# A change to a kernel

A Trainium2 kernel in raw Bass. Each change is traced through the code before it is run; then its result is given, and at the end why.

## The inputs

The reference program's inputs, by name, type and shape:

~~~text
x: float32 [128, 64, 384]
adj: float32 [128, 64, 64]
L0_gnn_W_left: float32 [2, 384, 384]
L0_gnn_W_right: float32 [2, 384, 384]
L0_gnn_W_lin: float32 [2, 384, 384]
L0_gnn_b_lin: float32 [2, 384]
L0_gnn_ln_a: float32 [2, 384]
L0_gnn_ln_b: float32 [2, 384]
L1_gnn_Wl: float32 [2, 384, 384]
L1_gnn_bl: float32 [2, 384]
L1_gnn_Ws: float32 [2, 384, 384]
L1_gnn_bs: float32 [2, 384]
L1_gnn_Wr: float32 [2, 384, 384]
L1_gnn_br: float32 [2, 384]
L1_gnn_ln_w: float32 [2, 384]
L1_gnn_ln_b: float32 [2, 384]
~~~

## The kernel

This version passes the check below. Parts that the changes do not touch are left out, as marked.

~~~python
from contextlib import ExitStack
import numpy as np
import concourse.bass as bass
from concourse import mybir
ALU = mybir.AluOpType
ACT = mybir.ActivationFunctionType
AX = mybir.AxisListType
F32 = mybir.dt.float32
F32R = mybir.dt.float32r
BF16 = mybir.dt.bfloat16
P = 128
NT = 4
TOK = NT * P
STREAMS = 2
UNITS = 4
# ... lines 16 to 35 left out
class Shared:
    def __init__(self, nc, ctx, H, layers):
        self.H = H
        self.KO = KO = H // P
        self.HC = H + 2
        def sb(name, shape, dt=F32):
            return ctx.enter_context(nc.sbuf_tensor("b_" + name, shape, dt))
# ... lines 43 to 51 left out
        self.bias = sb("bias", [P, 3, layers, H])
# ... lines 53 to 58 left out
        self.turn = [ctx.enter_context(nc.psum_tensor(f"b_turn{n}", [P, 512], F32)) for n in range(2)]
        self.work = [ctx.enter_context(nc.psum_tensor(f"b_work{n}", [P, 512], F32)) for n in range(RING)]
        self.score_ps = ctx.enter_context(nc.psum_tensor("b_score_ps", [P, NT, 2, P], F32))
        self.stored = [ctx.enter_context(nc.semaphore(f"b_stored{s}")) for s in range(STREAMS)]
        self.turned, self.turn_read, self.ht_ready, self.score_full = (
            ctx.enter_context(nc.semaphore("b_" + n)) for n in ("turned", "turn_read", "ht_ready", "score_full"))
        self.eye_ready, self.part_set = (ctx.enter_context(nc.semaphore("b_" + n)) for n in ("eye_ready", "part_set"))
        self.folded, self.next_split, self.next_small, self.bank_free = (
            ctx.enter_context(nc.semaphore("b_" + n)) for n in ("folded", "next_split", "next_small", "bank_free"))
# ... lines 68 to 83 left out
def gated_layers(nc, ctx, sh, x, x_t, adj, adj_t, w_left, w_right, w_lin_t, b_lin, ln_a, ln_b, table, x1,
                 next_w, next_b, next_ln_w, next_ln_b):
    H, KO, HC = sh.H, sh.KO, sh.HC
    const, w_hi, w_lo, x_in, a_tr = sh.const, sh.w_hi, sh.w_lo, sh.x_in, sh.a_tr
    z, turn, score_ps, stored = sh.z, sh.turn, sh.score_ps, sh.stored
    ht_hi, ht_lo = ([h[:, :, half, :] for h in sh.ht] for half in range(2))
    LAYERS = w_left.shape[0]
    B = x.shape[0]
    PASSES = B * x.shape[1] // (TOK * STREAMS)
# ... lines 93 to 99 left out
    x1_v = x1.rearrange("(i s t p) h -> i s p t h", s=STREAMS, t=NT, p=P)
# ... lines 101 to 103 left out
    with ExitStack() as overlaid:
        def late(name, shape, dt=F32):
            return ctx.enter_context(nc.sbuf_tensor("g_" + name, shape, dt))
        def sb(name, shape, dt=F32):
            return overlaid.enter_context(nc.sbuf_tensor("g_" + name, shape, dt))
        def sem(name):
            return ctx.enter_context(nc.semaphore("g_" + name))
        gain_f = late("gain_f", [P, KO])
        shift_f = late("shift_f", [P, KO])
# ... lines 113 to 119 stand in the diff
        sigma = late("sigma", [P, NT])
        denom = late("denom", [P, NT])
        rstd = late("rstd", [P, NT])
        fstats = late("fstats", [P, NT, 6])
        fmv = late("fmv", [P, NT, 2])
        offset = late("offset", [P, NT])
        foffset = [late(f"foffset{s}", [P, NT]) for s in range(STREAMS)]
        fvar = late("fvar", [P, NT])
        frstd = [late(f"frstd{s}", [P, NT]) for s in range(STREAMS)]
# ... lines 129 to 135 stand in the diff
        qv_lo = sb("qv_lo", [P, KO * 2 * TOK], F32R)
        v_full = sb("v_full", [P, NT, H])
        score_l = sb("score_l", [P, NT, P])
# ... lines 139 to 151 left out
        stage = [b[:, 0:KO, 0:H] for b in (v_full, z[0], z[1], x_res[0], x_res[1], z[0])]
# ... lines 153 to 160 left out
        res_loaded = [sem(f"res_loaded{s}") for s in range(STREAMS)]
# ... lines 162 to 172 left out
        offset_ready, foffset_ready = sem("offset_ready"), sem("foffset_ready")
        gained, scaled, summed, fstats_ready = sem("gained"), sem("scaled"), sem("summed"), sem("fstats_ready")
        fmean_ready, fvar_ready, frstd_ready, x1_ready = sem("fmean_ready"), sem("fvar_ready"), sem("frstd_ready"), sem("x1_ready")
# ... lines 176 to 185 left out
        def sync_program(sp):
# ... lines 187 to 216 left out
            def one_pass(i, last):
                for s in range(STREAMS):
                    wait(sp, summed, i * (STREAMS * NT) + (s + 1 - STREAMS) * NT)
                    sp.dma_start(x_res[s][:], x_v[i, s]).then_inc(res_loaded[s], 16)
# ... lines 221 to 223 left out
                    else:
                        sp.wait_ge(stored[s], 16 * 2)
# ... lines 226 to 238 left out
            def store_x1(i, s):
                sp.wait_ge(x1_ready, i * (STREAMS * NT) + NT * (s + 1))
                sp.dma_start(x1_v[i, s], z[s][:, :, 0:H]).then_inc(stored[s], 16)
# ... lines 242 to 249 left out
            def next_tables():
                for m in range(3):
                    sp.dma_start(sh.bias[:, m], next_b[m].partition_broadcast(P)).then_inc(next_small, 16)
# ... lines 253 to 258 left out
            one_pass(0, False)
            next_weights(0)
            next_weights(1)
            next_tables()
            with sp.Fori(1, PASSES - 1) as i:
# ... lines 264 to 270 stand in the diff
                s = unit - STREAMS
                pe.wait_ge(z_ready, i * (STREAMS * NT) + NT * (s + 1))
# ... lines 273 to 280 left out
            def query(i, unit, j):
                layer, s = divmod(unit % UNITS, STREAMS)
                d, m = divmod(j, KO)
                pe.wait_ge((x_split, ht_ready)[layer], (i * STREAMS + unit // UNITS * STREAMS + s + 1) * KO)
                pe.wait_ge((first_split, second_split)[layer], d + 1)
                bank = work_bank(i, query_use(unit, j))
                pairs = [(w[:, layer, d, k, m * P:(m + 1) * P], h[s][:, k, :])
# ... lines 288 to 303 left out
            def value(i, unit, t, uses=1):
                layer, s = divmod(unit % UNITS, STREAMS)
                pe.wait_ge((first_split, second_split)[layer], 3)
# ... lines 307 to 321 left out
            def next_scores():
                pe.wait_ge(sh.ht_ready, KO)
                pe.wait_ge(score_ready, nth(PASSES - 1, UNITS - 1, 1, 0))
                symmetric_scores(pe, sh, 0)
            def one_pass(i, last):
# ... lines 327 to 354 left out
        def scalar_program(act):
            def weight_hi(n):
                act.wait_ge(stage_in[n], 16)
                nc.scalar.activation(weight_halves[n][0], stage[n], ACT.Copy).then_inc(upper_split, 1)
# ... lines 359 to 366 left out
            def turn_out(i, unit, k):
# ... lines 368 to 371 left out
                else:
                    act.wait_ge(turned, (i * STREAMS + s) * KO + k + 1)
                    for out in (ht_full[:, k, :], ht_hi[s][:, k, :]):
                        op = nc.scalar.activation(out, turn[(s * KO + k) % 2][:], ACT.Relu,
                                                  bias=shift_f[:, k:k + 1], scale=gain_f[:, k:k + 1])
# ... lines 377 to 391 left out
            def contexts_out(i, unit):
                layer, s = divmod(unit % UNITS, STREAMS)
                if layer == 0:
                    act.wait_ge(stored[s], 16 * (i + unit // UNITS + 1))
                for t in range(NT):
                    use = context_use(unit, t)
                    act.wait_ge(work_full, used(i, use))
                    nc.scalar.activation(z[s][:, t, :], work[use % RING][:, 0:HC], ACT.Copy).then_inc(ctx_ready, 1)
            def final_normalise(i, s, tiles=NT):
                act.wait_ge(foffset_ready, i * STREAMS + s + 1)
                for t in range(tiles):
                    nc.scalar.activation(z[s][:, t, 0:H], z[s][:, t, 0:H], ACT.Identity, scale=frstd[s][:, t:t + 1],
                                         bias=foffset[s][:, t:t + 1]).then_inc(x1_ready, 1)
            def normalise(i, s):
                act.wait_ge(offset_ready, i * STREAMS + s + 1)
                for t in range(NT):
                    nc.scalar.activation(z[s][:, t, 0:H], z[s][:, t, 0:H], ACT.Identity, scale=rstd[:, t:t + 1],
                                         bias=offset[:, t:t + 1]).then_inc(z_ready, 1)
            def up_to_contexts(i, unit, last):
                more = not (last and unit == UNITS - 1)
                if more and layer_of(unit + 1) == 1:
                    for k in range(KO):
                        turn_out(i, unit + 1, k)
                if not more:
                    next_turn_out(0)
                    next_turn_out(1)
                    next_turn_out(2)
                exponentials(i, unit)
                value_hi(i, unit, 0)
                value_hi(i, unit, 1)
                probabilities_hi(i, unit)
                value_hi(i, unit, 2)
                value_hi(i, unit, 3)
                if more:
                    query_hi(i, unit + 1, 0)
                    contexts_out(i, unit)
            def one_pass(i, last):
                for unit in range(UNITS):
# ... lines 430 to 437 left out
                    if more:
# ... lines 439 to 445 left out
                        up_to_contexts(i, unit + 1, last)
                    if unit >= STREAMS and not last:
                        final_normalise(i, unit - STREAMS)
            for k in range(KO):
                turn_out(0, 0, k)
            weight_hi(0)
            weight_hi(1)
            weight_hi(2)
            query_hi(0, 0, 0)
            for j in range(1, QB):
                query_hi(0, 0, j)
                if j < 4:
                    weight_hi(j + 2)
# ... lines 459 to 461 left out
            up_to_contexts(0, 0, False)
            act.wait_ge(const_in, 16)
            nc.scalar.activation(sh.eye_r[:], eye, ACT.Copy).then_inc(sh.eye_ready, 1)
            with act.Fori(0, PASSES - 1) as i:
                one_pass(i, False)
            one_pass(PASSES - 1, True)
# ... lines 468 to 474 stand in the diff
                pool.wait_ge(upper_split, n + 1)
                hi, lo = weight_halves[n]
                nc.gpsimd.tensor_tensor(lo, stage[n], hi.bitcast(F32), ALU.subtract).then_inc(second_split, 1)
# ... lines 478 to 504 left out
            def final_roots(i, s):
                pool.wait_ge(fvar_ready, i * STREAMS + s + 1)
                nc.gpsimd.tensor_tensor(frstd[s][:], fvar[:], powers[:, 1, :], ALU.pow).then_inc(frstd_ready, 1)
            def one_pass(i, last):
                for unit in range(UNITS):
                    layer, s = divmod(unit, STREAMS)
# ... lines 511 to 533 left out
            nc.gpsimd.memset(powers[:, 0, 0:2], 0.5).then_inc(stored[0], 16)
            nc.gpsimd.memset(powers[:, 0, 2:NT], 0.5).then_inc(stored[1], 16)
# ... lines 536 to 555 left out
        def vector_program(dve):
            def weight_lo(n):
                dve.wait_ge(upper_split, n + 1)
                hi, lo = weight_halves[n]
                nc.vector.tensor_tensor(lo, stage[n], hi.bitcast(F32), ALU.subtract).then_inc(first_split, 1)
# ... lines 561 to 581 left out
            def query_lo(i, unit, j):
                d, m = divmod(j, KO)
                dve.wait_ge(q_hi_ready, nth(i, unit, QB, j))
                bank = work[query_use(unit, j) % RING][:].rearrange("p (t i) -> p t i", t=NT)
                op = nc.vector.tensor_tensor(q_lo[:, m, :, d, :], bank, q_hi[:, m, :, d, :].bitcast(F32),
                                             ALU.subtract)
                op.then_inc(work_free, 1)
# ... lines 589 to 611 left out
            def context_stats(i, unit, t, more=True):
                dve.wait_ge(ctx_ready, nth(i, unit, NT, t))
                nc.vector.bn_stats(stats[:, t, :], work[context_use(unit, t) % RING][:, 0:H])\
                    .then_inc(work_free if more else sh.bank_free, 1)
            def variances(i, unit, more=True):
                layer, s = divmod(unit, STREAMS)
# ... lines 618 to 628 left out
            def deviations(i, unit):
                layer = unit // STREAMS
# ... lines 631 to 638 left out
            def gain_and_shift(i, s, t):
                nc.vector.scalar_tensor_tensor(z[s][:, t, 0:H], z[s][:, t, 0:H], mv[:, t, 0:1], gain[:],
                                               ALU.subtract, ALU.mult).then_inc(gained, 1)
                dve.wait_ge(gained, i * (STREAMS * NT) + s * NT + t + 1)
                nc.vector.scalar_tensor_tensor(z[s][:, t, 0:H], z[s][:, t, 0:H], rstd[:, t:t + 1], shift[:],
                                               ALU.mult, ALU.add).then_inc(scaled, 1)
            def add_residual(i, s, tiles=range(NT)):
                dve.wait_ge(res_loaded[s], 16 * (i + 1))
                for t in tiles:
                    dve.wait_ge(scaled, i * (STREAMS * NT) + s * NT + t + 1)
                    nc.vector.scalar_tensor_tensor(z[s][:, t, 0:H], z[s][:, t, 0:H], 0.0, x_res[s][:, t, :],
                                                   ALU.max, ALU.add).then_inc(summed, 1)
            def final_stats(i, s, t):
                dve.wait_ge(summed, i * (STREAMS * NT) + s * NT + t + 1)
                nc.vector.bn_stats(fstats[:, t, :], z[s][:, t, 0:H]).then_inc(fstats_ready, 1)
            def final_var(i, s):
                dve.wait_ge(fstats_ready, i * (STREAMS * NT) + (s + 1) * NT)
                nc.vector.memset(fvar[:], 1e-5)
                for t in range(NT):
                    op = nc.vector.bn_aggr(fmv[:, t, :], fstats[:, t, :])
                op.then_inc(fmean_ready, 1)
                dve.wait_ge(fmean_ready, i * STREAMS + s + 1)
                nc.vector.tensor_tensor(fvar[:], fvar[:], fmv[:, :, 1], ALU.add).then_inc(fvar_ready, 1)
            def final_offset(i, s):
                dve.wait_ge(frstd_ready, i * STREAMS + s + 1)
                nc.vector.scalar_tensor_tensor(foffset[s][:], fmv[:, :, 0], -1.0, frstd[s][:], ALU.mult, ALU.mult)\
                    .then_inc(foffset_ready, 1)
            def one_pass(i, last):
                for unit in range(UNITS):
                    more = not (last and unit == UNITS - 1)
                    layer, s = divmod(unit, STREAMS)
                    if more:
                        variances(i, unit)
                        deviations(i, unit)
                        for j in range(1, QB):
                            query_lo(i, unit + 1, j)
                            if last and unit == UNITS - 2 and j == QB - 2:
                                next_flip(0)
                                next_flip(1)
                            if layer == 1 and j in (2, 3):
                                gain_and_shift(i, s, j - 2)
                        if layer == 1:
                            gain_and_shift(i, s, 2)
                            gain_and_shift(i, s, 3)
                        up_to_contexts(i, unit + 1, last, s if layer == 1 else None)
            def up_to_contexts(i, unit, last, s):
# ... lines 685 to 691 left out
                if s is not None and more:
                    add_residual(i, s)
# ... lines 694 to 701 left out
                biased_value(i, unit, 1)
                probabilities(i, unit)
                biased_value(i, unit, 2)
# ... lines 705 to 724 stand in the diff
                first_x_lo(k)
            weight_lo(0)
            weight_lo(1)
            query_lo(0, 0, 0)
            weight_lo(2)
            for j in range(1, QB):
                query_lo(0, 0, j)
            dve.wait_ge(bias_in, 16 * 5)
            up_to_contexts(0, 0, False, None)
            with dve.Fori(0, PASSES - 1) as i:
                one_pass(i, False)
            one_pass(PASSES - 1, True)
            end = PASSES - 1, STREAMS - 1
            class Tail:
                @staticmethod
                def variances():
                    variances(PASSES - 1, UNITS - 1, more=False)
                @staticmethod
                def deviations():
                    deviations(PASSES - 1, UNITS - 1)
                @staticmethod
# ... lines 746 to 761 stand in the diff
    H, KO, HC = sh.H, sh.KO, sh.HC
    const, w_hi, w_lo, x_in, a_tr = sh.const, sh.w_hi, sh.w_lo, sh.x_in, sh.a_tr
    bias, gain_f, shift_f, gain, shift = sh.bias, sh.gain_f, sh.shift_f, sh.gain, sh.shift
    x_loaded, adj_loaded = sh.x_loaded, sh.adj_loaded
    ht, z, turn, score_ps, stored = sh.ht, sh.z, sh.turn, sh.score_ps, sh.stored
# ... lines 767 to 770 left out
    PASSES = x1.shape[0] // (TOK * STREAMS)
# ... lines 772 to 782 left out
    gated_sync, gated_tensor, gated_scalar, gated_gpsimd, gated_vector = gated
    with ExitStack() as block_ctx:
        def sb(name, shape, dt=F32):
            return ctx.enter_context(nc.sbuf_tensor("s_" + name, shape, dt))
        def sem(name):
            return ctx.enter_context(nc.semaphore("s_" + name))
        keep = [[sb(f"keep{s}{n}", [P, NT, P]) for n in range(3)] for s in range(STREAMS)]
        x_res = [sb(f"x_res{s}", [P, NT, H]) for s in range(STREAMS)]
# ... lines 791 to 802 left out
        fstats = sb("fstats", [P, NT, 6])
# ... lines 804 to 809 left out
        foffset = [sb(f"foffset{s}", [P, NT]) for s in range(STREAMS)]
        fvar = sb("fvar", [P, NT])
        frstd = [sb(f"frstd{s}", [P, NT]) for s in range(STREAMS)]
# ... lines 813 to 835 left out
        offset_ready, foffset_ready = sem("offset_ready"), sem("foffset_ready")
        normed, gained, scaled, summed, fstats_ready = sem("normed"), sem("gained"), sem("scaled"), sem("summed"), sem("fstats_ready")
# ... lines 838 to 841 left out
        before = [16 * (PASSES + 1) for _ in range(STREAMS)]
# ... lines 843 to 848 left out
        stage = [b[:, 0:KO, 0:H] for b in (x_res[0], x_res[1], x_res[0])]
        block = block_ctx.enter_context(nc.Block())
        @block.sync
        def _(sp):
            store_last = gated_sync(sp)
# ... lines 854 to 858 left out
            def load_adj(i, s):
                for b in range(2):
# ... lines 861 to 874 stand in the diff
                    if not last:
                        sp.wait_ge(turned, nth(i, s, KO, KO - 1))
                        load_x(i + 1, s)
                for s in range(STREAMS):
# ... lines 879 to 884 stand in the diff
                        sp.dma_start(out_v[i, s][:, 0:half], z[s][:, 0:half, 0:H]).then_inc(stored[s], 16)
                        sp.wait_ge(last_ready, half)
                        sp.dma_start(out_v[i, s][:, half:], z[s][:, half:, 0:H]).then_inc(stored[s], 16)
# ... lines 888 to 894 stand in the diff
            for s in range(STREAMS):
                sp.wait_ge(stored[s], before[s] + 16 * (PASSES + s))
        @block.tensor
        def _(pe):
# ... lines 899 to 931 left out
            def values(i, unit, j):
                layer, s = divmod(unit, STREAMS)
# ... lines 934 to 957 left out
            def one_pass(i, last):
# ... lines 959 to 985 left out
        def _(act):
            gated_contexts_out, gated_normalise = gated_scalar(act)
            def weight_hi(n):
                act.wait_ge(stage_in[n], 16)
                nc.scalar.activation(w_hi[:, 1, n], stage[n], ACT.Copy).then_inc(upper_split, 1)
            def turn_out(i, unit, k):
                layer, s = divmod(unit % UNITS, STREAMS)
# ... lines 993 to 997 left out
                if layer == 1:
                    for out_ in (ht_hi[s][:, k, :], bank[:]):
                        op = nc.scalar.activation(out_, bank[:], ACT.Relu, bias=shift_f[:, k:k + 1],
                                                  scale=gain_f[:, k:k + 1])
# ... lines 1002 to 1008 left out
            def exponentials(i, unit):
                if layer_of(unit) == 0:
                    act.wait_ge(folded, nth(i, unit, 1, 0))
                    nc.scalar.activation(raw[0], score_ps[:, :, 0, :], ACT.Exp, scale=SCALE).then_inc(exp_ready, 1)
# ... lines 1013 to 1034 left out
            def final_normalise(i, s, tiles=NT):
                act.wait_ge(foffset_ready, i * STREAMS + s + 1)
                for t in range(tiles):
                    nc.scalar.activation(z[s][:, t, 0:H], z[s][:, t, 0:H], ACT.Identity, scale=frstd[s][:, t:t + 1],
                                         bias=foffset[s][:, t:t + 1]).then_inc(out_ready, 1)
            def normalise(i, unit, tiles):
                layer, s = divmod(unit, STREAMS)
                act.wait_ge(offset_ready, nth(i, unit, 1, 0))
                for t in tiles:
                    nc.scalar.activation(z[s][:, t, 0:H], z[s][:, t, 0:H], ACT.Identity, scale=rstd[:, t:t + 1],
                                         bias=offset[:, t:t + 1]).then_inc((z_ready, normed)[layer], 1)
# ... lines 1046 to 1053 left out
            def second_half(i, unit, more, tail):
# ... lines 1055 to 1059 left out
                if flip_next:
                    turn_out(i, unit + 1, 0)
                value_hi(i, unit, 7)
# ... lines 1063 to 1070 stand in the diff
                value_hi(i, unit, 9)
# ... lines 1072 to 1081 stand in the diff
                    if more:
                        first_half(i, unit + 1)
                        seed(i, unit + 1, 6)
                        normalise(i, unit, (0, 1))
                        value_hi(i, unit + 1, 3)
# ... lines 1087 to 1093 stand in the diff
                        final_normalise(i, unit - STREAMS, tiles=NT if more else NT // 2)
            act.wait_ge(sh.part_set, 1)
            act.wait_ge(sh.next_small, 16 * 7)
# ... lines 1097 to 1101 left out
            seed(0, 0, 3)
            probabilities_hi(0, 0)
            value_hi(0, 0, 0)
# ... lines 1105 to 1115 stand in the diff
            value_hi(0, 0, 7)
            seed(0, 0, 10)
            turn_out(0, 1, 1)
            value_hi(0, 0, 9)
# ... lines 1120 to 1125 stand in the diff
                one_pass(i, False)
            one_pass(PASSES - 1, True)
        @block.gpsimd
        def _(pool):
            gated_roots, gated_final_roots = gated_gpsimd(pool)
            def weight_lo(n):
                pool.wait_ge(upper_split, n + 1)
                for k in range(KO):
                    op = nc.gpsimd.tensor_tensor(w_lo[:, 1, n, k], stage[n][:, k], w_hi[:, 1, n, k].bitcast(F32),
                                                 ALU.subtract)
                op.then_inc(split, 1)
            def masks(i, s, first=False):
                pool.wait_ge(adj_loaded[s], 32 * (i + 1))
                if not first:
# ... lines 1140 to 1154 left out
            def final_roots(i, s):
                pool.wait_ge(fvar_ready, i * STREAMS + s + 1)
                nc.gpsimd.tensor_tensor(frstd[s][:], fvar[:], power[:], ALU.pow).then_inc(frstd_ready, 1)
            def gain_and_shift(i, s, t):
                done = i * (STREAMS * NT) + s * NT + t + 1
                pool.wait_ge(normed, done)
                nc.gpsimd.tensor_tensor(z[s][:, t, 0:H], z[s][:, t, 0:H], gain[:], ALU.mult).then_inc(gained, 1)
                pool.wait_ge(gained, done)
                nc.gpsimd.tensor_tensor(z[s][:, t, 0:H], z[s][:, t, 0:H], shift[:], ALU.add).then_inc(scaled, 1)
            def final_normalise(s):
                for t in range(NT):
                    nc.gpsimd.tensor_scalar(z[s][:, t, 0:H], z[s][:, t, 0:H], frstd[s][:, t:t + 1],
                                            foffset[s][:, t:t + 1], ALU.mult, ALU.add).then_inc(out_ready, 1)
            def one_pass(i, last, first=False):
                for unit in range(UNITS):
# ... lines 1170 to 1176 stand in the diff
                    if unit == UNITS - 1 and not last:
                        final_normalise(0)
                    if layer == 1:
                        for t in range(NT if more else LAST_GT):
                            gain_and_shift(i, s, t)
                            if t == 1:
                                diagonal(i, unit + 1)
# ... lines 1184 to 1197 stand in the diff
            nc.gpsimd.memset(power[:], -0.5).then_inc(power_set, 1)
# ... lines 1199 to 1206 stand in the diff
            one_pass(PASSES - 1, True)
        @block.vector
        def _(dve):
            gated = gated_vector(dve)
# ... lines 1211 to 1230 left out
            def biased_value(i, unit, j):
                layer = layer_of(unit)
# ... lines 1233 to 1238 left out
                else:
                    dve.wait_ge(work_full, nth(i, unit, WN, j))
                    nc.vector.tensor_tensor(v_own[:, t, 0:H], bank[:, 0:H], bias[:, side, layer, :], ALU.add)\
# ... lines 1242 to 1253 left out
                    dve.wait_ge(prob_hi_ready, nth(i, unit, 2, n))
                    nc.vector.tensor_tensor(prob_lo[n][:], side_prob[n], prob_hi[n][:].bitcast(F32), ALU.subtract)\
                        .then_inc(prob_lo_ready, 1)
# ... lines 1257 to 1265 stand in the diff
                    j = VB + t
                    bank = work[(unit * WN + j) % RING]
                    dve.wait_ge(work_full, nth(i, unit, WN, j))
                    nc.vector.scalar_tensor_tensor(z[s][:, t, 0:H + 1], v_own[:, t, :], own[:, t:t + 1],
                                                   bank[:, 0:H + 1], ALU.mult, ALU.add).then_inc(work_free, 1)
                    dve.wait_ge(work_free, freed(i, unit, j))
                    nc.vector.bn_stats(stats[:, t, :], z[s][:, t, 0:H]).then_inc(stats_ready, 1)
            def variances(i, unit):
                layer, s = divmod(unit, STREAMS)
                dve.wait_ge(stats_ready, nth(i, unit, NT, NT - 1))
                nc.vector.scalar_tensor_tensor(total[:], exp_sum[unit % 2][:], 1e-10, z[s][:, :, H], ALU.mult,
                                               ALU.add).then_inc(total_begun, 1)
# ... lines 1278 to 1285 left out
                nc.vector.tensor_tensor(var[:], mv[:, :, 1], total[:], ALU.add).then_inc(var_ready, 1)
# ... lines 1287 to 1290 left out
            def last_gain_and_shift(s):
# ... lines 1292 to 1294 left out
                for t in range(LAST_GT, NT):
                    dve.wait_ge(own_gained, t - LAST_GT + 1)
                    nc.vector.scalar_tensor_tensor(z[s][:, t, 0:H], z[s][:, t, 0:H], rstd[:, t:t + 1], shift[:],
                                                   ALU.mult, ALU.add).then_inc(own_scaled, 1)
            def add_residual(i, s, tiles, by_pool=NT):
                dve.wait_ge(x_copied[s], 16 * (i + 1))
                for t in tiles:
                    if t < by_pool:
                        dve.wait_ge(scaled, i * (STREAMS * NT) + s * NT + t + 1)
                    else:
                        dve.wait_ge(own_scaled, t - by_pool + 1)
                    nc.vector.scalar_tensor_tensor(z[s][:, t, 0:H], z[s][:, t, 0:H], 0.0, x_res[s][:, t, :],
                                                   ALU.max, ALU.add).then_inc(summed, 1)
            def final_stats(i, s):
                for t in range(NT):
                    dve.wait_ge(summed, i * (STREAMS * NT) + s * NT + t + 1)
                    nc.vector.bn_stats(fstats[:, t, :], z[s][:, t, 0:H]).then_inc(fstats_ready, 1)
            def final_var(i, s):
                dve.wait_ge(fstats_ready, i * (STREAMS * NT) + (s + 1) * NT)
                nc.vector.memset(fvar[:], 1e-5)
                for t in range(NT):
                    op = nc.vector.bn_aggr(fmv[:, t, :], fstats[:, t, :])
                op.then_inc(fmean_ready, 1)
                dve.wait_ge(fmean_ready, i * STREAMS + s + 1)
                nc.vector.tensor_tensor(fvar[:], fvar[:], fmv[:, :, 1], ALU.add).then_inc(fvar_ready, 1)
            def final_offset(i, s):
                dve.wait_ge(frstd_ready, i * STREAMS + s + 1)
                nc.vector.scalar_tensor_tensor(foffset[s][:], fmv[:, :, 0], -1.0, frstd[s][:], ALU.mult, ALU.mult)\
                    .then_inc(foffset_ready, 1)
            def final_normalise(i, s):
                dve.wait_ge(foffset_ready, i * STREAMS + s + 1)
# ... lines 1326 to 1332 stand in the diff
                probabilities(i, unit)
                for j in range(3, 6):
# ... lines 1335 to 1343 stand in the diff
                biased_value(i, unit, 8)
                if more:
# ... lines 1346 to 1348 left out
                biased_value(i, unit, 9)
                if more:
# ... lines 1351 to 1364 stand in the diff
                for unit in range(UNITS):
                    layer, s = divmod(unit, STREAMS)
                    variances(i, unit)
                    if not (last and unit == UNITS - 1):
                        if layer_of(unit + 1) == 1:
# ... lines 1370 to 1382 stand in the diff
                        add_residual(i, s, range(NT), LAST_GT)
                        final_stats(i, s)
                        final_var(i, s)
                        final_offset(i, s)
                        final_normalise(i, s)
            gated.variances()
            probabilities(0, 0)
            dve.wait_ge(sh.next_small, 16 * 7)
            biased_value(0, 0, 0)
# ... lines 1392 to 1412 stand in the diff
            biased_value(0, 0, 8)
# ... lines 1414 to 1425 stand in the diff
            one_pass(PASSES - 1, True)
def resnorm_graph_blocks(nc, x, x_t, adj, adj_t, w, table, out):
    B, S, H = x.shape
    assert S == P // 2 and H % P == 0 and B * S % (TOK * STREAMS) == 0
    x1 = nc.dram_tensor("x1", (B * S, H), F32).ap()
    second = ([w["L1_gnn_Wl"], w["L1_gnn_Wr"], w["L1_gnn_Ws"]], [w["L1_gnn_bl"], w["L1_gnn_br"], w["L1_gnn_bs"]],
              w["L1_gnn_ln_w"], w["L1_gnn_ln_b"])
    with ExitStack() as ctx:
        sh = Shared(nc, ctx, H, w["L0_gnn_W_left"].shape[0])
        gated = gated_layers(nc, ctx, sh, x, x_t, adj, adj_t, w["L0_gnn_W_left"], w["L0_gnn_W_right"],
                             w["L0_gnn_W_lin"], w["L0_gnn_b_lin"], w["L0_gnn_ln_a"], w["L0_gnn_ln_b"], table, x1,
                             *second)
        softmax_layers(nc, ctx, sh, gated, x1, adj_t, second[0], table, out)
# ... lines 1439 to 1459 left out
~~~

## The check

Each version is built for the chip and then run in the instruction-level simulator with its race detector on. The run must end, and the outputs must be finite and agree with the reference within bounds. A version can fail by a data race, a semaphore race, a deadlock, NaN or inf, wrong values, a read of memory that it has not written, or a refusal by the build. The simulator fills memory that was never written with NaN and refuses most reads of bytes that still belong to an earlier tile.

## Change 1, to the kernel above

~~~diff
--- before.py
+++ after.py
@@ -113,7 +113,7 @@
         gain = late("gain", [P, H])
         shift = late("shift", [P, H])
         powers = late("powers", [P, 2, NT])
-        x_res1 = late("x_res1", [P, NT, H])
+        x_res = [late(f"x_res{s}", [P, NT, H]) for s in range(STREAMS)]
         stats = late("stats", [P, NT, 6])
         mv = late("mv", [P, NT, 2])
         var = late("var", [P, NT])
@@ -129,7 +129,6 @@
         next_stage = [sb(f"next_stage{n}", [P, KO, H]) for n in range(2)]
         ht_full = sb("ht_full", [P, KO, TOK])
         bias = sb("bias", [P, LAYERS, H])
-        x_res = [sb("x_res0", [P, NT, H]), x_res1]
         a_nat = [sb(f"a_nat{s}", [P, NT, P]) for s in range(STREAMS)]
         keep_l = [sb(f"keep_l{s}", [P, NT, P]) for s in range(STREAMS)]
         qv_hi = sb("qv_hi", [P, KO * 2 * TOK], F32R)
@@ -264,7 +263,8 @@
                 one_pass(i, False)
             one_pass(PASSES - 1, True)
             def store_last(s):
-                store_x1(PASSES - 1, s)
+                sp.wait_ge(x1_ready, (PASSES - 1) * (STREAMS * NT) + NT * (s + 1))
+                sp.dma_start(x1_v[PASSES - 1, s], x_res[s][:]).then_inc(stored[s], 16)
             return store_last
         def tensor_program(pe):
             def turn_block(i, unit, k):
@@ -468,7 +468,10 @@
             def last_contexts_out():
                 contexts_out(PASSES - 1, UNITS - 1)
             def last_normalise(s):
-                final_normalise(PASSES - 1, s)
+                act.wait_ge(foffset_ready, (PASSES - 1) * STREAMS + s + 1)
+                for t in range(NT):
+                    nc.scalar.activation(x_res[s][:, t, :], x_res[s][:, t, :], ACT.Identity, scale=frstd[s][:, t:t + 1],
+                                         bias=foffset[s][:, t:t + 1]).then_inc(x1_ready, 1)
             return last_contexts_out, last_normalise
         def gpsimd_program(pool):
             def weight_lo(n):
@@ -705,20 +708,21 @@
                 probabilities_lo(i, unit)
                 biased_value(i, unit, 3, uses=1 if more else 2)
                 if not more:
-                    add_residual(i, s)
+                    for t in range(NT):
+                        context_stats(i, unit, t, more)
+                    return
                 if s is not None:
                     for t in range(NT - 1):
                         final_stats(i, s, t)
-                if more:
-                    query_lo(i, unit + 1, 0)
-                context_stats(i, unit, 0, more)
+                query_lo(i, unit + 1, 0)
+                context_stats(i, unit, 0)
                 if s is not None:
                     final_stats(i, s, NT - 1)
-                context_stats(i, unit, 1, more)
+                context_stats(i, unit, 1)
                 if s is not None:
                     final_var(i, s)
-                context_stats(i, unit, 2, more)
-                context_stats(i, unit, 3, more)
+                context_stats(i, unit, 2)
+                context_stats(i, unit, 3)
                 if s is not None:
                     final_offset(i, s)
             for k in range(KO):
@@ -746,16 +750,21 @@
                 def gain_and_shift(t):
                     gain_and_shift(*end, t)
                 @staticmethod
-                def residual_and_stats(tiles):
-                    add_residual(*end, tiles)
-                    for t in tiles:
-                        final_stats(*end, t)
+                def residual(s, t):
+                    dve.wait_ge(res_loaded[s], 16 * PASSES)
+                    dve.wait_ge(scaled, (PASSES - 1) * (STREAMS * NT) + s * NT + t + 1)
+                    nc.vector.scalar_tensor_tensor(x_res[s][:, t, :], z[s][:, t, 0:H], 0.0, x_res[s][:, t, :],
+                                                   ALU.max, ALU.add).then_inc(summed, 1)
                 @staticmethod
-                def final_var():
-                    final_var(*end)
+                def final_stats(s, t):
+                    dve.wait_ge(summed, (PASSES - 1) * (STREAMS * NT) + s * NT + t + 1)
+                    nc.vector.bn_stats(fstats[:, t, :], x_res[s][:, t, :]).then_inc(fstats_ready, 1)
                 @staticmethod
-                def final_offset():
-                    final_offset(*end)
+                def final_var(s):
+                    final_var(PASSES - 1, s)
+                @staticmethod
+                def final_offset(s):
+                    final_offset(PASSES - 1, s)
             return Tail
     return sync_program, tensor_program, scalar_program, gpsimd_program, vector_program
 def softmax_layers(nc, ctx, sh, gated, x1, adj_t, w_nbr_t, table, out):
@@ -861,14 +870,12 @@
                     h = slice(b * 64, b * 64 + 64)
                     sp.dma_start(a_tr[s][h, :, h], adj_t_v[i, s, b]).then_inc(adj_loaded[s], 16)
             sp.wait_ge(folded, 1)
-            store_last(0)
             load_weight(0)
             load_weight(1)
             sp.wait_ge(split, 1)
             load_weight(2)
-            store_last(1)
             sp.wait_ge(split, SIDES)
-            def one_pass(i, last):
+            def one_pass(i, last, first=False):
                 for s in range(STREAMS):
                     wait(sp, summed, i * (STREAMS * NT) + (s + 1 - STREAMS) * NT)
                     sp.dma_start(x_res[s][:], x_v[i, s]).then_inc(x_copied[s], 16)
@@ -879,6 +886,8 @@
                     if not last:
                         sp.wait_ge(keep_ready[s], i + 1)
                         load_adj(i + 1, s)
+                    if first:
+                        store_last(s)
                     if last and s == STREAMS - 1:
                         half = NT // 2
                         sp.wait_ge(out_ready, i * (STREAMS * NT) + NT * s + half)
@@ -888,7 +897,7 @@
                     else:
                         sp.wait_ge(out_ready, i * (STREAMS * NT) + NT * (s + 1))
                         sp.dma_start(out_v[i, s], z[s][:, :, 0:H]).then_inc(stored[s], 16)
-            one_pass(0, False)
+            one_pass(0, False, first=True)
             with sp.Fori(1, PASSES - 1) as i:
                 one_pass(i, False)
             one_pass(PASSES - 1, True)
@@ -1063,8 +1072,6 @@
                 seed(i, unit, 10)
                 if flip_next:
                     turn_out(i, unit + 1, 1)
-                if tail:
-                    gated_normalise(1)
                 if turn_next:
                     turn_out(i, unit + 1, 0)
                     turn_out(i, unit + 1, 1)
@@ -1072,10 +1079,12 @@
                 if more:
                     turn_out(i, unit + 1, 2)
                 value_hi(i, unit, 10)
-                if tail:
-                    weight_hi(2)
                 if more:
                     copy_part(i, unit + 1)
+                if tail == 1:
+                    weight_hi(2)
+                if tail in (2, 3):
+                    gated_normalise(tail - 2)
             def one_pass(i, last, first=False):
                 for unit in range(UNITS):
                     more = not (last and unit == UNITS - 1)
@@ -1087,7 +1096,7 @@
                         normalise(i, unit, (2, 3))
                         value_hi(i, unit + 1, 4)
                         seed(i, unit + 1, 7)
-                        second_half(i, unit + 1, not (last and unit == UNITS - 2), first and unit == 0)
+                        second_half(i, unit + 1, not (last and unit == UNITS - 2), unit + 1 if first else None)
                     else:
                         normalise(i, unit, range(LAST_GT))
                     if last and unit >= STREAMS:
@@ -1105,11 +1114,9 @@
             value_hi(0, 0, 1)
             seed(0, 0, 4)
             seed(0, 0, 6)
-            gated_normalise(0)
             value_hi(0, 0, 3)
             value_hi(0, 0, 4)
             seed(0, 0, 7)
-            weight_hi(0)
             value_hi(0, 0, 6)
             seed(0, 0, 9)
             turn_out(0, 1, 0)
@@ -1120,6 +1127,7 @@
             turn_out(0, 1, 2)
             value_hi(0, 0, 10)
             copy_part(0, 1)
+            weight_hi(0)
             weight_hi(1)
             one_pass(0, False, first=True)
             with act.Fori(1, PASSES - 1) as i:
@@ -1170,7 +1178,7 @@
                     layer, s = divmod(unit, STREAMS)
                     more = not (last and unit == UNITS - 1)
                     roots(i, unit)
-                    if first and unit == 0:
+                    if first and unit == 2:
                         gated_final_roots(1)
                     if unit == 0 and not first:
                         final_normalise(1)
@@ -1184,14 +1192,17 @@
                     elif more:
                         diagonal(i, unit + 1)
                     if first and unit == 0:
+                        weight_lo(0)
+                        weight_lo(1)
                         weight_lo(2)
                     if layer == 1:
                         final_roots(i, s)
+                    if first and unit == 1:
+                        gated_final_roots(0)
                     if not last and unit % STREAMS == 1:
                         masks(i + 1, unit // STREAMS)
             pool.wait_ge(sh.next_split, SIDES)
             masks(0, 0, first=True)
-            gated_final_roots(0)
             gated_roots()
             pool.wait_ge(folded, 1)
             pool.wait_ge(sh.next_small, 16 * 7)
@@ -1199,8 +1210,6 @@
             pool.wait_ge(power_set, 1)
             diagonal(0, 0)
             masks(0, 1, first=True)
-            weight_lo(0)
-            weight_lo(1)
             one_pass(0, False, first=True)
             with pool.Fori(1, PASSES - 1) as i:
                 one_pass(i, False)
@@ -1257,9 +1266,9 @@
             def own_probability(i, unit):
                 dve.wait_ge(diag_ready, nth(i, unit, 1, 0))
                 nc.vector.tensor_reduce(own[:], expo[:], AX.X, ALU.add).then_inc(own_ready, 1)
-            def contexts_out(i, unit):
+            def contexts_out(i, unit, first=False):
                 layer, s = divmod(unit % UNITS, STREAMS)
-                if layer == 0:
+                if layer == 0 and not first:
                     dve.wait_ge(stored[s], before[s] + 16 * (i + unit // UNITS))
                 dve.wait_ge(own_ready, nth(i, unit, 1, 0))
                 for t in range(NT):
@@ -1326,7 +1335,7 @@
                 for t in range(NT // 2, NT):
                     nc.vector.tensor_scalar(z[s][:, t, 0:H], z[s][:, t, 0:H], frstd[s][:, t:t + 1], foffset[s][:, t:t + 1],
                                             ALU.mult, ALU.add).then_inc(last_ready, 1)
-            def up_to_contexts(i, unit, last, s):
+            def up_to_contexts(i, unit, last, s, tail=None):
                 more = not (last and unit == UNITS - 1)
                 flip_next = more and layer_of(unit + 1) == 0
                 turn_next = more and layer_of(unit + 1) == 1
@@ -1335,9 +1344,20 @@
                     biased_value(i, unit, j)
                     if flip_next and j < 5:
                         flip_block(i, unit + 1, j - 3)
+                    if tail == 1 and j < 5:
+                        gated.gain_and_shift(j - 1)
+                    if tail == 2:
+                        gated.final_stats(0, j - 3)
                 probabilities_lo(i, unit)
                 biased_value(i, unit, 6)
+                if tail == 1:
+                    gated.residual(1, 0)
+                if tail == 2:
+                    gated.final_stats(0, 3)
+                    gated.final_var(0)
                 biased_value(i, unit, 7)
+                if tail == 1:
+                    gated.residual(1, 1)
                 if flip_next:
                     turn_lo(i, unit + 1, 0)
                     flip_block(i, unit + 1, 2)
@@ -1351,14 +1371,26 @@
                     turn_lo(i, unit + 1, 2)
                 biased_value(i, unit, 10)
                 own_probability(i, unit)
+                if tail == 1:
+                    gated.residual(1, 2)
+                if tail == 2:
+                    gated.final_offset(0)
+                    gated.final_stats(1, 0)
+                    gated.final_stats(1, 1)
                 if s is not None:
                     add_residual(i, s, (0, 1))
                 biased_value(i, unit, 11)
+                if tail == 1:
+                    gated.residual(1, 3)
+                if tail == 2:
+                    gated.final_stats(1, 2)
+                    gated.final_stats(1, 3)
+                    gated.final_var(1)
                 if s is not None:
                     add_residual(i, s, (2, 3))
                     final_stats(i, s)
                     final_var(i, s)
-                contexts_out(i, unit)
+                contexts_out(i, unit, tail == 1)
                 if s is not None:
                     final_offset(i, s)
             def one_pass(i, last, first=False):
@@ -1370,13 +1402,10 @@
                             maximum(i, unit + 1)
                         for j in range(SIDES):
                             biased_value(i, unit + 1, j)
-                            if first and unit == 0 and j == 0:
-                                gated.residual_and_stats((3,))
-                                gated.final_var()
                         deviations(i, unit)
-                        if first and unit == 0:
-                            gated.final_offset()
-                        up_to_contexts(i, unit + 1, last, s if layer == 1 else None)
+                        if first and unit == 2:
+                            gated.final_offset(1)
+                        up_to_contexts(i, unit + 1, last, s if layer == 1 else None, unit + 1 if first else None)
                     else:
                         deviations(i, unit)
                         last_gain_and_shift(s)
@@ -1392,21 +1421,20 @@
             gated.deviations()
             probabilities_lo(0, 0)
             biased_value(0, 0, 1)
-            gated.gain_and_shift(0)
+            gated.residual(0, 0)
             biased_value(0, 0, 2)
-            gated.gain_and_shift(1)
             nc.vector.memset(v_own[:, :, H:H + 1], 1.0)
             nc.vector.memset(v_hi[:, :, :, H:HC].bitcast(F32), 1.0)
             nc.vector.memset(v_lo[:, :, :, H:HC].bitcast(F32), 0.0)
             biased_value(0, 0, 3)
-            gated.gain_and_shift(2)
+            gated.residual(0, 1)
             biased_value(0, 0, 4)
-            gated.gain_and_shift(3)
             flip_block(0, 1, 0)
             biased_value(0, 0, 5)
             flip_block(0, 1, 1)
+            gated.residual(0, 2)
             biased_value(0, 0, 6)
-            gated.residual_and_stats((0,))
+            gated.gain_and_shift(0)
             biased_value(0, 0, 7)
             turn_lo(0, 1, 0)
             flip_block(0, 1, 2)
@@ -1414,12 +1442,12 @@
             turn_lo(0, 1, 1)
             biased_value(0, 0, 9)
             turn_lo(0, 1, 2)
-            gated.residual_and_stats((1,))
             biased_value(0, 0, 10)
             own_probability(0, 0)
-            gated.residual_and_stats((2,))
+            gated.residual(0, 3)
             biased_value(0, 0, 11)
-            contexts_out(0, 0)
+            gated.gain_and_shift(1)
+            contexts_out(0, 0, True)
             one_pass(0, False, first=True)
             with dve.Fori(1, PASSES - 1) as i:
                 one_pass(i, False)
~~~

### Trace

1. The hunks in order.
- Gated `x_res[0]` moves from the overlaid stack to the late stack.
- `store_last` and `last_normalise` work on gated `x_res[s]` instead of `z[s]`.
- Gated `up_to_contexts` returns early for the final unit, after four `context_stats`, without residual or final statistics.
- `Tail` gains `residual(s, t)`, `final_stats(s, t)`, `final_var(s)` and `final_offset(s)`.
- Softmax sync: both `store_last` calls move into pass 0.
- ACT: `gated_normalise(0/1)` move to the ends of second halves 2 and 3, and `weight_hi(0..2)` move later.
- Pool: `gated_final_roots(0)` moves after unit 1, `(1)` moves into unit 2, and `weight_lo(0..2)` move to unit 0.
- DVE: `contexts_out(..., first)` skips the `stored` wait for units 0 and 1. Tail work is spread over warm-up and units 1 to 3.

2. Tail coverage. Are all tiles done once, in the order the counts need? `residual(0, 0..3)` runs in warm-up. `gain_and_shift(0)` and `(1)` run in warm-up; with tail 1, j=3 and j=4 give `gain_and_shift(2)` and `(3)`. `residual(1, 0..3)` follow in unit 1. With B=(PASSES-1)*8, `scaled` is B+4 after gated unit 2, so residual(0,t) waits B+t+1, already met. Residual(1,t) waits B+4+t+1, met by the same queue's earlier increments. `summed` climbs to B+4, then B+8. Counts agree.

3. Final statistics. Tail 2 gives `final_stats(0, 0..2)` at j=3..5, then (0,3) and `final_var(0)`, which waits `fstats_ready` >= B+4. After that come `final_offset(0)`, `final_stats(1, 0..3)` and `final_var(1)` at B+8. Could the `fvar` memset of stream 1 hit Pool's read for stream 0? `final_offset` first does `dve.wait_ge(frstd_ready, i * STREAMS + s + 1)`, which Pool's pow increments. That closes it. `fmv` and `fstats` of stream 0 are consumed earlier on DVE, and DVE's own waits on `fmean_ready` and `fstats_ready` in `final_var` cover those reads before the rewrites.

4. Name resolution. `final_var(PASSES - 1, s)` sits in a static method. A class scope is not searched from its functions, so it calls the outer two-argument function. There is no recursion.

5. Deadlock between Pool and DVE. Pool unit 1 issues `diagonal(i, 2)`, then `gated_final_roots(0)` waits for `fvar_ready`. DVE reaches `final_var(0)` after biased value 6 of unit 2, before `own_probability(0,2)`. Its `final_offset(0)` needs only that Pool root. Pool unit 2 runs `roots(0,2)`, fed by `variances(0,2)`, then root 1; `final_var(1)` lies before those variances. DVE calls `final_offset(1)` after `deviations(0,2)`. The waits point backwards, with no cycle.

6. ACT. Tail 2 ends with `gated_normalise(0)`, needing `foffset_ready` from DVE after biased value 10 and own probability. ACT has already issued `value_hi(i, unit, 10)`. Tail 3 needs `final_offset(1)`, which DVE issued before `up_to_contexts(0,3)`. `x1_ready` thus rises to B+4, then B+8. The ACT writes to `x_res[s]` follow all DVE readers, since `final_stats` precede `final_offset`.

7. Weights. Sync loads 0 and 1, waits `split` 1, loads 2, then waits for SIDES. ACT does `weight_hi(0)` and `(1)` before `one_pass`, and `weight_hi(2)` at the end of second half 1. Pool unit 0 issues `diagonal(0,1)` before blocking in `weight_lo`, so DVE's `own_probability(0,1)` is fed. Sync needs `split` for `load_adj(1,0)`, which Pool wants only after unit 1. `copy_part(0,2)` now precedes `weight_hi(2)`; its waits are left out, and no visible line ties it to the layer 1 weights.

8. Sync order in pass 0. `load_adj(1,0)` comes before `store_last(0)`, so `masks(1,0)` is not held by it. Store 0 waits for ACT second half 2, and the output store waits for Pool unit 3. `store_last(1)` is later, with data ready by second half 3. No earlier consumer depends on it.

9. Removed wait on `stored` in `contexts_out`. `z[0]` is overwritten at softmax unit 0. Its last readers are `residual(0, t)` on DVE, covered by DVE's own wait on `gained` in `gain_and_shift(1)` before `contexts_out(0, 0, True)`; the final x1 DMA now reads `x_res[0]`. The pass PASSES-2 x1 store was waited for by gated ACT `stored[s] >= 16 * (i + 1)` at i=PASSES-1. `z[1]` likewise: DVE's own waits in `contexts_out(0,1,True)`, on `own_ready` and then on `work_free` per tile, cover `residual(1, t)` before each overwrite.

10. Count of `stored`. It holds 16 from the memset, 16*PASSES from x1, then 16 per output. The next DVE wait for stream 0, in unit 4, is `before + 16` = 16*(PASSES+2). Both the x1 DMA and the output DMA must finish, as that is every increment issued by then. The later output store follows that wait through `out_ready`. No ambiguous completion meets it.

11. DRAM x1. Could softmax read the last rows before `store_last` lands? The transposed read of pass PASSES-1 is issued in pass PASSES-2. Stream 0 is ordered: `out_ready` 8 follows `roots(1,0)`, which follows DVE's wait at `before + 16`. For stream 1 that wait occurs at `contexts_out(1,1)`, and sync sees it through `out_ready` 16, before pass 2. With PASSES >= 4, `load_x(PASSES-1, 1)` is after that. With PASSES of 3 it would depend on a wait inside `load_x`. That body is left out, so this remains a risk at a small PASSES.

12. Overlay. Removing `store_last(0)` before `load_weight(0)` drops its wait on `x1_ready`. The old buffer sharing the region of `load_weight(1)`, gated `x_res[0]`, is now late and outside it. Other overlaid buffers (`bias`, `a_nat`, `keep_l`) shift down under softmax `x_res`; `sp.wait_ge(folded, 1)` remains. The increment of `folded` is left out, so whether it follows all gated value work is not visible.

13. Space. The late stack keeps NT*H*4 more bytes per partition during softmax. Several buffers are unprinted, so no total forms. Operands are SBUF fp32 of equal shapes, legal on DVE and ACT.

14. Weighing. No printed line yields a fault. The riskiest new access is DVE writing `z[0]` without a `stored` wait, closed by `sp.dma_start(x1_v[PASSES - 1, s], x_res[s][:])`, which takes the DMA off `z`. Remaining doubts are the early weight load over overlaid memory, last-row x1 ordering at a small PASSES, and space. The forecast is a pass.

Verdict before the run: it passes the check (chance of passing: 69 in 100).

### Result

The version passed the check. It also gave the right result on a Trainium2 chip.

## Why change 1 passed

A near version deadlocked:

~~~text
DeadlockException: Deadlock detected!
simulate(): machine quiescent with 51 timeline(s) still parked — deadlock:
  core 0 I-250: parked on SemWait { wait: SyncWait { sync_type: semaphore, id: 216, ant_name: Some("s_out_ready"), wait_mode: sem_ge_imm, wait_value: Some(4), wait_reg: None }, receive_overhead_ns: 0 }
  core 0 I-2890: parked on SemWait { wait: SyncWait { sync_type: semaphore, id: 198, ant_name: Some("s_seeded"), wait_mode: sem_ge_reg, wait_value: None, wait_reg: Some("PE_tmp_2887") }, receive_overhead_ns: 29 }
[cut]
~~~

From that version to this one:

~~~diff
--- before.py
+++ after.py
@@ -1179,4 +1179,6 @@
                     more = not (last and unit == UNITS - 1)
                     roots(i, unit)
+                    if first and unit == 2:
+                        gated_final_roots(1)
                     if unit == 0 and not first:
                         final_normalise(1)
@@ -1196,8 +1198,8 @@
                     if layer == 1:
                         final_roots(i, s)
+                    if first and unit == 1:
+                        gated_final_roots(0)
                     if not last and unit % STREAMS == 1:
                         masks(i + 1, unit // STREAMS)
-                    if first and unit in (1, 2):
-                        gated_final_roots(unit - 1)
             pool.wait_ge(sh.next_split, SIDES)
             masks(0, 0, first=True)
~~~

The fragile place is root 1 in Pool's first pass. DVE calls `gated.final_offset(1)` after `deviations(0, 2)`. It waits for the gated `frstd_ready` at a count that only `gated_final_roots(1)` completes. Only afterwards does DVE enter `up_to_contexts` for unit 3, where the softmax `final_var(0, 0)` raises the `fvar_ready` that Pool's `final_roots(0, 0)` awaits at the end of unit 2.

This version puts `if first and unit == 2:` / `gated_final_roots(1)` right after `roots(i, unit)`. Its input comes from `gated.final_var(1)` in `up_to_contexts` for unit 2, already issued, so nothing waits backwards.

The near version called root 1 after `final_roots(i, s)`. Pool then waited for DVE's unit 3 while DVE waited for Pool's root 1: a cycle. The message fits. `s_out_ready` at 4 is sync's first output store, so `store_last(0)` had already been issued and root 0 had worked. Pool never reached unit 3, whose `final_normalise(0)` gives those increments. The `s_seeded` wait is likely PE starving downstream; the printed part of the message does not name the Pool and DVE pair.

The rule, read from the code: on in-order queues, a producer must not stand behind a wait that its own consumer satisfies later. The move of root 0 ahead of `masks` is not tied to this message.

The trace in hindsight. The forecast was right. Step 5 decided it: root 1 follows `roots(0,2)`, and `final_var(1)` precedes `variances(0,2)`. It never named `final_roots(0, 0)`, the wait that makes the position critical, so its "no cycle" was right but incompletely argued. Two details are false, and neither touches the forecast. Step 12 lists `bias` among the buffers that shift down, but `bias` is declared before the removed `x_res0`; only the buffers declared after it, such as `a_nat` and `keep_l`, move down relative to the softmax buffers. Step 1 overstates the moves: `weight_hi(1)` stays just before `one_pass`, and Pool's `weight_lo(2)` was already in unit 0. The counts agree on recount: B+4 and B+8 for `summed`, and 16*(PASSES+2) for the first softmax `stored` wait. Steps 7, 11, 12 and 13 rested on left-out lines. The build settles the space doubt. The clean race-detector run settles the overlay and x1 ordering at the tested shape; a smaller PASSES is not run.

To carry over. When tail work of one phase is woven into another phase's loop on several in-order queues, check each moved producer against every wait ahead of it on its queue, and ask whether that wait's increment comes after the consumer of the moved work.
